# A change to a kernel

A Trainium2 kernel in Tile for eight cores. Each change is traced through the code before it is run; then its result is given, and at the end why.

## The inputs

The reference program's inputs, by name, type and shape, before any split over the cores:

~~~text
x: bfloat16 [2708, 128]
adj: bfloat16 [2708, 2708]
L0_gnn_Wq: bfloat16 [128, 128]
L0_gnn_bq: bfloat16 [128]
L0_gnn_Wk: bfloat16 [128, 128]
L0_gnn_bk: bfloat16 [128]
L0_gnn_Wv: bfloat16 [128, 128]
L0_gnn_bv: bfloat16 [128]
L0_gnn_Ws: bfloat16 [128, 128]
L0_gnn_bs: bfloat16 [128]
L0_gnn_Wb: bfloat16 [384, 1]
L1_gnn_msg_w: bfloat16 [128, 256]
L1_gnn_msg_b: bfloat16 [128]
L1_gnn_upd_w: bfloat16 [128, 256]
L1_gnn_upd_b: bfloat16 [128]
L1_gnn_ln_w: bfloat16 [128]
L1_gnn_ln_b: bfloat16 [128]
~~~

## The kernel

This version passes the check below. Parts that the changes do not touch are left out, as marked.

~~~python
import numpy as np
import ml_dtypes
from concourse import mybir
import concourse.bass as bass
N = 2708
D = 128
NP = 8
R = 113
CS = 341
NT = NP * CS
NB = 11
G = NT // NB
GP = CS // NB
TT = 13
NPS = 5
SL = TT * 128
KT = [(0, 5), (5, 9), (9, 13)]
GRP = [([0], 0, 5, 636), ([1, 2], 5, 13, 1020)]
# ... lines 19 to 21 left out
Alu = mybir.AluOpType
Act = mybir.ActivationFunctionType
AX = mybir.AxisListType
F32 = mybir.dt.float32
F16 = mybir.dt.float16
BF = mybir.dt.bfloat16
I32 = mybir.dt.int32
U32 = mybir.dt.uint32
U16 = mybir.dt.uint16
def input_shard_spec():
    return {}
def _consts():
# ... lines 34 to 45 left out
    kk = np.concatenate([np.arange(b - a) for a, b in KT])
    f32[:, 88:101] = p[:, None] + 128 * kk[None, :]
# ... lines 48 to 52 left out
def pieces(a, b):
    return [(o, min(512, b - o)) for o in range(a, b, 512)]
def kernel(tc, ins, outs):
    nc = tc.nc
    V, S, P, PE, SY = nc.vector, nc.scalar, nc.gpsimd, nc.tensor, nc.sync
# ... lines 58 to 61 left out
    with tc.sbuf_pool(name="w", bufs=1) as w, tc.sbuf_pool(name="wk", bufs=2) as wk, \
            tc.psum_pool(name="ps", bufs=1) as ps:
        def psum(tag, shape, dt=F32, bufs=1):
            return ps.tile(shape, dt, name=tag, tag=tag, bufs=bufs)
# ... lines 66 to 69 left out
        xo = w.tile([128, 3, D], BF, name="xo")
        S.dma_start(out=bc[:], in_=db[:, :])
        P.memset(xs[64:96, 2, 512:1024], 0.0)
        P.memset(xo[96:128, :, :], 0.0)
        pid = SY.partition_id()
        SY.dma_start(out=adjt[0][0:R, 0:N], in_=adj[bass.DynSlice(pid, R, 24), :])
        SY.dma_start(out=adjt[1][0:R, 0:N], in_=adj[bass.DynSlice(pid + 8, R, 24), :])
# ... lines 77 to 83 left out
        for t in range(3):
            n = R if t < 2 else 112
            SY.dma_start(out=xo[0:n, t, :], in_=x[bass.DynSlice(pid + 8 * t, n, 24), :])
        SY.dma_start(out=xo[112:113, 2, :], in_=x[bass.DynSlice(lastrow, 1), :])
        Wq = w.tile([128, 2, D], BF, name="Wqs")
        Wk = w.tile([128, D], BF, name="Wk")
        Wv = w.tile([128, D], BF, name="Wv")
        brow = w.tile([1, 5, D], BF, name="brow")
# ... lines 92 to 94 left out
        for k, nm in enumerate(["L0_gnn_bq", "L0_gnn_bs"]):
            SY.dma_start(out=brow[0:1, k, :], in_=ins[nm][:].rearrange("(o f) -> o f", o=1))
        bkc16 = w.tile([128, 1], BF, name="bkc16")
        SY.dma_start(out=bkc16[:], in_=ins["L0_gnn_bk"][:].rearrange("(f o) -> f o", o=1))
        SY.dma_start(out=Wv[:], in_=ins["L0_gnn_Wv"][:, :])
        SY.dma_start(out=brow[0:1, 2, :], in_=ins["L0_gnn_bv"][:].rearrange("(o f) -> o f", o=1))
        Wb3 = w.tile([128, 3, D], BF, name="Wb3")
        SY.dma_start(out=Wb3[:], in_=ins["L0_gnn_Wb"][:, :].rearrange("(k f) o -> (o k) f", k=3).partition_broadcast(128))
        mw = w.tile([128, 256], BF, name="mw")
        uw = w.tile([128, 256], BF, name="uw")
        SY.dma_start(out=mw[:], in_=ins["L1_gnn_msg_w"][:, :])
        SY.dma_start(out=uw[:], in_=ins["L1_gnn_upd_w"][:, :])
        for k, nm in ((3, "L1_gnn_msg_b"), (4, "L1_gnn_upd_b")):
            SY.dma_start(out=brow[0:1, k, :], in_=ins[nm][:].rearrange("(o f) -> o f", o=1))
        lnw = w.tile([128, 2, D], BF, name="lnw")
        SY.dma_start(out=lnw[:, 0, :], in_=ins["L1_gnn_ln_w"][:].partition_broadcast(128))
        SY.dma_start(out=lnw[:, 1, :], in_=ins["L1_gnn_ln_b"][:].partition_broadcast(128))
        pidc = w.tile([128, 1], F32, name="pidc")
        SY.dma_start(out=pidc[:], in_=did[bass.DynSlice(pid, 1), :].rearrange("a b -> (a b)").partition_broadcast(128))
        ident = bc[:, 0:128]
# ... lines 115 to 125 left out
        dum = w.tile([128, 512], BF, name="dum")
        V.memset(dum[:], 0.0)
        sm = ps.tile([128, 512], F32, name="sm")
        pk = ps.tile([128, 512], F32, name="pk")
        pk2 = ps.tile([128, 512], F32, name="pk2")
        pdum = psum("pf", [128, 512], F32, NPS)
        for _ in range(13):
            PE.matmul(pdum[:], dum[:, 0:128], dum[:], start=True, stop=True)
        S.preload_act_table_set("natural_log_exp_and_others")
        for t in range(3):
            V.memset(adjt[t][:, N:NT], 0.0)
        capt = w.tile([128, G], F16, name="capt")
        V.memset(capt[:], CAP - 40.0)
        magic = w.tile([128, 2], F32, name="magic")
        V.memset(magic[:, 0:1], MAGIC)
        V.memset(magic[:, 1:2], -MAGIC)
        onesb = w.tile([1, 128], BF, name="onesb")
        V.memset(onesb[:], 1.0)
        iE0 = w.tile([128, 640], F16, name="iE0")
        P.iota(iE0[:], [[1, 640]], base=0, channel_multiplier=0, allow_small_or_imprecise_dtypes=True)
        iE = w.tile([128, 640], F16, name="iE")
        V.tensor_scalar(iE[:], iE0[:], 0.5, None, Alu.add)
        xT = w.tile([128, NP, CS], BF, name="xT")
        P.memset(xT[:, :, 339:341], 0.0)
# ... lines 150 to 161 stand in the diff
        for t in range(3):
            E = (KT[t][1] - KT[t][0]) * 128
            P.memset(st[t][:, E:E + 1], 1.0)
        wsb = [w.tile([128, G + 1], F16, name=f"wsb{t}") for t in range(3)]
        R2 = [w.tile([128, G + 1], F16, name=f"R2{t}") for t in range(3)]
        for t in range(3):
            P.memset(wsb[t][:, 0:1], 0.0)
            P.memset(R2[t][:, 0:1], 0.0)
        sid = w.tile([128, NB + 1, 128], F16, name="sid")
        for b in range(NB):
            V.tensor_scalar(sid[:, b, :], ident, float(2048 + 2 ** b if b else 2048), None, Alu.mult)
        V.tensor_copy(sid[:, NB, :], ident)
        halfr = w.tile([1, 128 + G], F16, name="halfr")
# ... lines 175 to 180 stand in the diff
            pd = psum("pf", [128, 512], F32, NPS)
            for _ in range(n):
                PE.matmul(pd[:], dum[:, 0:128], dum[:], start=True, stop=True)
        def table(q0):
            pt = psum("pf", [128, 2, 512], BF, NPS)
            for q in range(2):
                for ct in range(3):
                    n = 128 if ct < 2 else 83
                    PE.transpose(pt[:, q, ct * 128:ct * 128 + n], xs[0:n, ct, (q0 + q) * 128:(q0 + q + 1) * 128],
                                 ident[0:n, 0:n])
            (S.copy if q0 < 4 else V.tensor_copy)(xT[:, q0:q0 + 2, 0:339], pt[:, :, 0:339])
        ST = w.tile([128, SL], F16, name="ST")
        Sm = w.tile([128, TT, 128], BF, name="Sm")
        idxw = w.tile([128, TT * 8], U16, name="idxw")
        Gs = w.tile([128, TT], F32, name="Gs")
        V2 = w.tile([128, TT], F32, name="V2")
        bs = w.tile([128, TT], F32, name="bs")
        ro = w.tile([128, TT, 2], F32, name="ro")
        tot = w.tile([128, 3], F16, name="tot")
        offs = w.tile([128, 3, 3], F32, name="offs")
        R1 = [w.tile([128, 512], F16, name=f"R1{t}") for t in range(3)]
        mask = [w.tile([128, NT], BF, name=f"mask{t}") for t in range(3)]
        def pkv(t):
            return pk2[:, 0:G] if t == 2 else pk[:, t * 256:t * 256 + G]
        clt = [w.tile([128, 640], F16, name=f"cl{t}") for t in range(3)]
        def masks(t):
            V.tensor_scalar(mask[t][0:R, :], adjt[t][0:R, :], 0.0, None, Alu.not_equal)
        def words(t, a=0, b=NB + 2):
            mv = mask[t][0:R, :].rearrange("p (c q) -> p q c", q=8)
            for i in range(a, b):
                if i == 0:
                    PE.matmul(pkv(t), halfr[0:1, 0:128], halfr[0:1, 128:128 + G], start=True, stop=False)
                else:
                    PE.matmul(pkv(t), sid[0:R, i - 1, :], mv[:, :, (i - 1) % NB::NB], start=False, stop=(i == NB + 1))
        def counts(t):
            mf = wk.tile([128, G], F32, name="mf")
            S.activation(mf[:], pkv(t), Act.Identity, bias=magic[:, 0:1], scale=1.0 / 2048)
            with nc.allow_low_precision(reason="counts are integers, exact up to the slot capacity"):
                S.activation(R2[t][:, 1:G + 1], mf[:], Act.Identity, bias=magic[:, 1:2], accum_out=tot[:, t:t + 1])
            P.tensor_scalar(offs[:, t, 2:3], tot[:, t:t + 1], 0.5, None, Alu.mult)
        def prefix(t):
            PE.matmul(sm[:, 2 * t:2 * t + 1], tri, tot[:, t:t + 1], start=True, stop=True)
            PE.matmul(sm[:, 2 * t + 1:2 * t + 2], tri1, tot[:, t:t + 1], start=True, stop=True)
            V.tensor_scalar(offs[:, t, 0:2], sm[:, 2 * t:2 * t + 2], CAP, -CAP, Alu.min, Alu.max)
            P.tensor_copy(R1[t][:, 0:1], offs[:, t, 0:1])
            P.tensor_copy(R3[:, t, 1:2], offs[:, t, 0:1])
        def dist(t):
            k0, k1 = KT[t]
            E = (k1 - k0) * 128
            cl = clt[t]
            S.activation(cl[:, 0:E], iE[:, 0:E], Act.Abs, bias=offs[:, t, 1:2])
        def select(t):
            k0, k1 = KT[t]
            E = (k1 - k0) * 128
            V.tensor_tensor_scan(R1[t][:, 1:G], capt[:, 0:G - 1], R2[t][:, 1:G], offs[:, t, 0:1], Alu.min, Alu.add)
            V.tensor_scalar(ST[:, k0 * 128:k1 * 128], clt[t][:, 0:E], offs[:, t, 2:3], None, Alu.is_lt)
        def starts(t):
            E = (KT[t][1] - KT[t][0]) * 128
            P.tensor_scalar(st[t][:, 0:E], iE0[:, 0:E], offs[:, t, 0:1], None, Alu.is_equal)
        def diffs(t):
            V.scalar_tensor_tensor(wsb[t][:, 1:G + 1], pkv(t), 1.0 / 2048, R2[t][:, 1:G + 1], Alu.mult, Alu.subtract)
            V.tensor_tensor(R1[t][:, G:2 * G], wsb[t][:, 1:G + 1], wsb[t][:, 0:G], Alu.subtract)
        def fetch(t, a, b):
            for k in range(a, b):
                lh = ST[:, k * 128:(k + 1) * 128]
                pf = psum("pf", [128, 512], F32, NPS)
                PE.matmul(pf[:, 0:2 * G], lh, R1[t][:, 0:2 * G], start=True, stop=False)
                PE.matmul(pf[:, G:2 * G], lh, R2[t][:, 0:G], start=False, stop=True)
                sg = wk.tile([128, G], BF, name="sg", bufs=3)
                S.activation(sg[:], pf[:, 0:G], Act.Sign, bias=ebias[:, k:k + 1], scale=-1.0,
                             accum_out=Gs[:, k:k + 1])
                jk = wk.tile([128, G], BF, name="jk")
                V.scalar_tensor_tensor(jk[:], sg[:], 1.0, pf[:, G:2 * G], Alu.add, Alu.mult,
                                       accum_out=V2[:, k:k + 1])
        def rowof(t):
            k0, k1 = KT[t]
            for k in range(k0, k1):
                PE.matmul(sm[:, 8 + 2 * k:10 + 2 * k], ST[:, k * 128:(k + 1) * 128], R3[:, t, :], start=True, stop=True)
            V.tensor_copy(ro[:, k0:k1, :], sm[:, 8 + 2 * k0:8 + 2 * k1].rearrange("p (t c) -> p t c", c=2))
        def decode(grp):
            tiles, k0, k1, gn = grp
            T = k1 - k0
            sl = slice(k0, k1)
            Vi = wk.tile([128, 8], I32, name="Vi")
            V.tensor_scalar(Vi[:, 0:T], V2[:, sl], 1024.0, 1023.5, Alu.mult, Alu.add)
            kin = wk.tile([128, 8], F32, name="kin")
            V.tensor_tensor(kin[:, 0:T], ecol[:, sl], ro[:, sl, 1], Alu.subtract)
            yield
            cx = wk.tile([128, 8], I32, name="cx")
            V.tensor_scalar(cx[:, 0:T], Vi[:, 0:T], 11, None, Alu.arith_shift_right)
            bits = wk.tile([128, 8, NB], I32, name="bits")
            V.tensor_tensor(bits[:, 0:T, :], Vi[:, 0:T].unsqueeze(2).to_broadcast([128, T, NB]),
                            shf[:, 0:T, :], Alu.logical_shift_right)
            yield
            V.tensor_scalar(bits[:, 0:T, :], bits[:, 0:T, :], 1, None, Alu.bitwise_and)
            V.tensor_tensor(kin[:, 0:T], kin[:, 0:T], cx[:, 0:T], Alu.subtract)
            yield
            cb_ = wk.tile([128, 8, NB], F32, name="cb_")
            V.tensor_tensor_scan(cb_[:, 0:T, :].rearrange("p t b -> p (t b)"), nfirst[:, 0:T * NB],
                                 bits[:, 0:T, :].rearrange("p t b -> p (t b)"), 0.0, Alu.mult, Alu.add)
            yield
            V.tensor_tensor(cb_[:, 0:T, :], cb_[:, 0:T, :], kin[:, 0:T].unsqueeze(2).to_broadcast([128, T, NB]),
                            Alu.is_le)
            yield
            V.tensor_reduce(bs[:, sl], cb_[:, 0:T, :], AX.X, Alu.add)
            yield
            jf = wk.tile([128, 8], F16, name="jf")
            V.scalar_tensor_tensor(jf[:, 0:T], Gs[:, sl], NB * 0.5, bs[:, sl], Alu.mult, Alu.add)
            yield
            rw = wk.tile([128, 8, 8], F16, name="rw")
            V.tensor_tensor(rw[:, 0:T, :], jf[:, 0:T].unsqueeze(2).to_broadcast([128, T, 8]),
                            blk.unsqueeze(1).to_broadcast([128, T, 8]), Alu.mult)
            yield
            pw = sm[:, 40 + k0 * 8:40 + k1 * 8]
            PE.matmul(pw[:, 0:T * 8], wrapm, rw[:, 0:T, :].rearrange("p t q -> p (t q)"), start=True, stop=True)
            V.tensor_scalar(idxw[:, k0 * 8:k1 * 8], pw[:, 0:T * 8], float(NB * (G - 2) // 2), float(NT - 1),
                            Alu.add, Alu.min)
        def gather(grp, table):
            tiles, k0, k1, gn = grp
            P.indirect_copy(xe[:, k0 * 128:k0 * 128 + gn, :], table[:].rearrange("p q (c o) -> p (q c) o", o=1),
                            idxw[:, k0 * 8:k1 * 8], True)
        P.tensor_copy(R3[:, :, 0], rid.to_broadcast([128, 3]))
        Qs = w.tile([128, SL], F16, name="Qs")
# ... lines 304 to 310 stand in the diff
                PE.transpose(pt[:, t * 128:(t + 1) * 128], xo[:, t, :], ident)
            S.copy(xoT[:].rearrange("p t f -> p (t f)"), pt[:, 0:384])
        def queries():
            for a, dst in ((0, qs), (1, xr)):
                pq = psum("pf", [128, 4, 128], F32, NPS)
                PE.matmul(pq[:, 0:3, :], onesb[:], brow[0:1, a:a + 1, :].to_broadcast([1, 3, D]), start=True, stop=False)
                for t in range(3):
                    PE.matmul(pq[:, t, :], xoT[:, t, :], Wq[:, a, :], start=False, stop=(t == 2))
# ... lines 319 to 328 stand in the diff
            for t in tiles:
                a, b = KT[t]
                for (o, n) in pieces(a * 128, b * 128):
                    pq = psum("pf", [128, 512], F32, NPS)
                    PE.matmul(pq[:, 0:n], qs[:, t, :], ST[:, o:o + n], start=True, stop=True)
                    S.copy(Qs[:, o:o + n], pq[:, 0:n])
        M, E = 96, 640
        brk = w.tile([M, E], F32, name="brk")
        def breaks():
            for (o, n) in pieces(0, E):
                pb = psum("pf", [128, 512], F32, NPS)
                mm = []
                for t in range(3):
                    Et = (KT[t][1] - KT[t][0]) * 128
                    f1 = min(o + n, Et)
                    if f1 > o:
                        mm.append((mkw[:, 68 - 32 * t:68 - 32 * t + M], st[t][:, o:f1], slice(0, f1 - o)))
                    r0 = max(o, E - Et)
                    lo, m = E - o - n + 1, o + n - r0
                    mm.append((mkw[:, 64 - 32 * t:64 - 32 * t + M], st[t][:, lo:lo + m][:, ::-1], slice(r0 - o, n)))
                for i, (lh, rh, sl) in enumerate(mm):
                    PE.matmul(pb[0:M, sl], lh, rh, start=(i == 0), stop=(i == len(mm) - 1))
                S.copy(brk[:, o:o + n], pb[0:M, 0:n])
        def onehot(grp):
            tiles, k0, k1, gn = grp
            for k in range(k0, k1, 4):
                m = min(4, k1 - k)
                pt = psum("pf", [128, 8, 128], F16, NPS)
                for j in range(m):
                    PE.transpose(pt[:, j, :], ST[:, (k + j) * 128:(k + j + 1) * 128], sid[:, NB, :])
                S.copy(Sm[:, k:k + m, :], pt[:, 0:m, :])
        bkc = w.tile([128, 1], F32, name="bkc")
        P.tensor_copy(bkc[:], bkc16[:])
        w13 = w.tile([128, D], F32, name="w13")
        w23 = w.tile([128, D], F32, name="w23")
# ... lines 364 to 371 stand in the diff
            V.tensor_tensor(xx[:], xo[:], xr[:], Alu.add)
        x1 = w.tile([128, 3, D], F32, name="x1")
        x1b = w.tile([128, 3, D], BF, name="x1b")
        SC = float(1.0 / np.sqrt(32.0))
        mv0 = w.tile([128, 3, 2], F32, name="mv0")
        rs0 = w.tile([128, 3], F32, name="rs0")
        xeT = xe[:].rearrange("p e o -> p (e o)")
        pr = w.tile([128, SL], BF, name="pr")
        fb = w.tile([M, E], F32, name="fb")
# ... lines 381 to 388 stand in the diff
            for (o, n) in pieces(grp[1] * 128, grp[2] * 128):
                pkk = psum("pf", [128, 512], F32, NPS)
                PE.matmul(pkk[:, 0:n], Wk[:], xeT[:, o:o + n], start=True, stop=True)
                V.scalar_tensor_tensor(pr[:, o:o + n], pkk[:, 0:n], bkc[:], Qs[:, o:o + n], Alu.add, Alu.mult)
        def values(k0, k1):
            for k in range(k0, k1, 4):
                m = min(4, k1 - k)
                pvp = psum("pf", [128, 512], F32, NPS)
                for j in range(m):
                    PE.matmul(pvp[:, j * 128:(j + 1) * 128].rearrange("p (c h) -> p c h", h=4), onesb[:], bvT,
                              start=(j == 0), stop=False)
# ... lines 400 to 406 stand in the diff
                pl = psum("pf", [128, 512], F32, NPS)
                mm = []
                for t in range(3):
                    s0, Et = KT[t][0] * 128, (KT[t][1] - KT[t][0]) * 128
                    f1 = min(o + n, Et)
                    if f1 > o:
                        mm.append((bow[:, 68 - 32 * t:68 - 32 * t + M], pr[:, s0 + o:s0 + f1], slice(0, f1 - o)))
                    r0 = max(o, E - Et)
                    lo, m = E - o - n, o + n - r0
                    mm.append((bow[:, 64 - 32 * t:64 - 32 * t + M], pr[:, s0 + lo:s0 + lo + m][:, ::-1], slice(r0 - o, n)))
# ... lines 417 to 436 stand in the diff
            for t in range(3):
# ... lines 438 to 469 stand in the diff
            st6 = w.tile([128, 3, 6], F32, name="st6")
            for t in range(3):
                V.scalar_tensor_tensor(y[:, t, :], y[:, t, :], z[:, t:t + 1], xx[:, t, :], Alu.mult, Alu.add)
            for t in range(3):
                V.bn_stats(st6[:, t, :], y[:, t, :])
            for t in range(3):
                V.bn_aggr(mv0[:, t, :], st6[:, t, :])
            S.activation(rs0[:], mv0[:, :, 1], Act.Ln, bias=epsc[:])
            S.activation(rs0[:], rs0[:], Act.Exp, scale=-0.5)
            for t in range(3):
# ... lines 480 to 488 stand in the diff
        def edgepos():
            gi = w.tile([128, TT], I32, name="gi")
            V.tensor_scalar(gi[:], Gs[:], 0.5, float(G // 2 - 1), Alu.mult, Alu.add)
            pj = w.tile([128, TT], I32, name="pj")
            V.tensor_scalar(pj[:], gi[:], 1058.0, None, Alu.mult)
            yield
            V.tensor_scalar(pj[:], pj[:], 15, None, Alu.arith_shift_right)
            cj = w.tile([128, TT], F32, name="cj")
            V.scalar_tensor_tensor(cj[:], pj[:], -float(GP), gi[:], Alu.mult, Alu.add)
            yield
            V.scalar_tensor_tensor(cj[:], cj[:], float(NB), bs[:], Alu.mult, Alu.add)
            V.scalar_tensor_tensor(cj[:], cj[:], 8.0, pj[:], Alu.mult, Alu.add)
            yield
            V.tensor_scalar(cj[:], cj[:], float(N - 1), None, Alu.min)
            ir = w.tile([128, TT], F32, name="ir")
            V.tensor_scalar(ir[:], ro[:, :, 0], 24.0, pidc[:], Alu.mult, Alu.add)
            yield
            for t in range(3):
                a, b = KT[t]
                V.tensor_scalar(ir[:, a:b], ir[:, a:b], float(8 * t - 24), 0.0, Alu.add, Alu.max)
            V.tensor_scalar(ir[:], ir[:], float(N - 1), None, Alu.min)
            yield
            V.scalar_tensor_tensor(fi[:], ir[:], float(N), cj[:], Alu.mult, Alu.add)
        ae = w.tile([128, TT], BF, name="ae")
        def indirect():
            for k in range(TT):
                P.indirect_dma_start(out=ae[:, k:k + 1], out_offset=None,
                                     in_=adj[:, :].rearrange("a b -> (a b)").rearrange("(a o) -> a o", o=1),
                                     in_offset=bass.IndirectOffsetOnAxis(ap=fi[:, k:k + 1], axis=0))
        Sa = w.tile([128, TT, 128], BF, name="Sa")
        aef = w.tile([128, TT], F32, name="aef")
        def wsum():
            for (_, k0, k1, gn) in GRP:
# ... lines 522 to 538 stand in the diff
                PE.matmul(pmb[:, t * 128:(t + 1) * 128], onesb[:], brow[0:1, 3, :], start=False, stop=True)
            S.copy(ss[:].rearrange("p t f -> p (t f)"), pmb[:, 0:384])
# ... lines 541 to 561 stand in the diff
                phs.append(ph)
# ... lines 563 to 599 stand in the diff
            nt = t1 - t0
            with tc.collective(replica_groups=[list(range(8))], shared_outs=[ev[:, t0:t1]], sems=1) as cc:
                (recv,) = cc.sems
                cc.remote_dma_broadcast_einops(ev[:, t0:t1], yo[0:R, t0:t1], remote_sem=recv, repeat="R p t f -> S p t R f")
                cc.wait_inc(recv, 16, acquire=[ev[:, t0:t1]])
            SY.dma_start(out=out[0:2688, :].rearrange("(r t q) c -> r t (q c)", t=3, q=8)[:, t0:t1, :],
                         in_=ev[0:112, t0:t1].rearrange("p t q f -> p t (q f)"))
            a = 2688 + 8 * t0
            n = min(2688 + 8 * t1, N) - a
            SY.dma_start(out=out[a:a + n, :].rearrange("(o a) c -> o (a c)", o=1),
                         in_=ev[112:113, t0:t1].rearrange("p t q f -> p (t q f)")[:, 0:n * D])
        ET = mybir.EngineType
        with tc.manual_schedule(engines={ET.PE, ET.DVE, ET.Activation, ET.Pool}):
            masks(0)
            words(0)
            counts(0)
            masks(1)
            words(1, 0, 7)
            prefix(0)
            words(1, 7)
            dist(0)
            masks(2)
            counts(1)
            diffs(0)
            select(0)
# ... lines 625 to 639 left out
            fetch(0, 3, 4)
            select(2)
            fetch(0, 4, 5)
            rowof(0)
            for q0 in range(0, NP, 2):
                table(q0)
            dA = decode(GRP[0])
            next(dA)
            for k in range(5, 9):
                fetch(1, k, k + 1)
                next(dA)
            rowof(1)
            for k in range(9, 12):
                fetch(2, k, k + 1)
                next(dA)
            for _ in dA:
                pass
            gather(GRP[0], xT)
            fetch(2, 12, 13)
            rowof(2)
            own()
            queries()
            qedge(GRP[0])
            warm(2)
# ... lines 664 to 704 stand in the diff
~~~

## The check

Each version is built for the chip and then run in the instruction-level simulator with its race detector on. The run must end, and the outputs must be finite and agree with the reference within bounds. A version can fail by a data race, a semaphore race, a deadlock, NaN or inf, wrong values, a read of memory that it has not written, or a refusal by the build. The simulator fills memory that was never written with NaN and refuses most reads of bytes that still belong to an earlier tile. Tile gives a tile its slot at its first write; tiles of one tag take their slots in the order in which the code first writes them, while other ready work may be reordered; a deadlock over slots is found when the kernel is built.

## Change 1, to the kernel above

~~~diff
--- before.py
+++ after.py
@@ -150,12 +150,12 @@
         xe = w.tile([128, SL, 1], BF, name="xe")
         for (_, k0, k1, gn) in GRP:
             P.memset(xe[:, k0 * 128 + gn:k1 * 128, :], 0.0)
-        mhalf = w.tile([128, 2], F32, name="mhalf")
+        mhalf = w.tile([128, 3], F32, name="mhalf")
         P.memset(mhalf[:], -0.5)
         epsc = w.tile([128, 1], F32, name="epsc")
         P.memset(epsc[:], 1e-5)
-        x1oT = w.tile([128, CS], BF, name="x1oT")
-        P.memset(x1oT[:, 339:341], 0.0)
+        x1oT = w.tile([64, CS, 2], BF, name="x1oT")
+        P.memset(x1oT[:, 339:341, :], 0.0)
         x1c = w.tile([128, 3, 128], BF, name="x1c")
         P.memset(x1c[:, :, R:128], 0.0)
         st = [w.tile([128, 648], BF, name=f"st{t}") for t in range(3)]
@@ -175,6 +175,8 @@
         P.memset(halfr[0:1, 0:128], -1023.5)
         P.memset(halfr[0:1, 128:128 + G], 1.0)
         R3 = w.tile([128, 3, 2], F16, name="R3")
+        idx2 = w.tile([128, 57], U16, name="idx2")
+        V.memset(idx2[:], 0.0)
         idf = w.tile([128, 96], F32, name="idf")
         V.tensor_copy(idf[:], ident[:, 0:96])
         def warm(n):
@@ -304,7 +306,7 @@
         xoT = w.tile([128, 3, 128], BF, name="xoT")
         qs = w.tile([128, 3, D], F16, name="qs")
         xr = w.tile([128, 3, D], F32, name="xr")
-        wT = w.tile([128, 4, D], BF, name="wT")
+        wT = w.tile([128, 5, D], BF, name="wT")
         def own():
             pt = psum("pf", [128, 1024], BF, NPS)
             for t in range(3):
@@ -319,10 +321,11 @@
                 S.copy(dst[:], pq[:, 0:3, :])
         def weights():
             pt = psum("pf", [128, 1024], BF, NPS)
-            for k in range(4):
-                src = (mw if k < 2 else uw)[:, (k % 2) * 128:(k % 2) * 128 + 128]
-                PE.transpose(pt[:, k * 128:(k + 1) * 128], src, ident)
-            S.copy(wT[:].rearrange("p t f -> p (t f)"), pt[:, 0:512])
+            for i, src in enumerate((mw[:, 0:128], uw[:, 0:128], uw[:, 128:256])):
+                PE.transpose(pt[:, i * 128:(i + 1) * 128], src, ident)
+            for f in range(2):
+                PE.transpose(pt[:, (3 + f) * 128:(4 + f) * 128], mwd[:, f, :], ident)
+            S.copy(wT[:].rearrange("p t f -> p (t f)"), pt[:, 0:640])
         Qs = w.tile([128, SL], F16, name="Qs")
         def qedge(grp):
             tiles, k0, k1, gn = grp
@@ -364,8 +367,24 @@
         zx = w.tile([128, 3], F32, name="zx")
         xx = w.tile([128, 3, D], F32, name="xx")
         P.tensor_tensor(w13[:], Wb3[:, 0, :], Wb3[:, 2, :], Alu.add)
+        wvm = w.tile([128, 2, D], F32, name="wvm")
+        wvz = w.tile([128, 4], BF, name="wvz")
+        bvz = w.tile([1, 4], BF, name="bvz")
+        w13h = w13[:].rearrange("p (c h) -> p h c", h=4)
+        P.tensor_tensor(wvm[:, 0, :].rearrange("p (h c) -> p h c", h=4), Wv[:].rearrange("p (h c) -> p h c", h=4),
+                        w13h, Alu.mult)
+        P.tensor_tensor(wvm[0:1, 1, :].rearrange("p (h c) -> p h c", h=4),
+                        brow[0:1, 2, :].rearrange("p (h c) -> p h c", h=4), w13h[0:1], Alu.mult)
         P.tensor_tensor(w23[:], Wb3[:, 1, :], Wb3[:, 2, :], Alu.subtract)
         jk2 = w.tile([128, 3, D], F32, name="jk2")
+        mwd = w.tile([128, 2, 128], BF, name="mwd")
+        for f in range(2):
+            P.tensor_copy(mwd[:, f, :].rearrange("p (r c) -> p r c", r=2),
+                          mw[:, 128 + 64 * f:192 + 64 * f].unsqueeze(1).to_broadcast([128, 2, 64]))
+        def vz():
+            with nc.allow_low_precision(reason="bf16 weights of the gate"):
+                V.tensor_reduce(wvz[:], wvm[:, 0, :].rearrange("p (h c) -> p h c", h=4), AX.X, Alu.add)
+                V.tensor_reduce(bvz[:], wvm[0:1, 1, :].rearrange("p (h c) -> p h c", h=4), AX.X, Alu.add)
         def xrdot():
             for t in range(3):
                 V.scalar_tensor_tensor(jk2[:, t, :], xr[:, t, :], 1.0, w23[:], Alu.mult, Alu.mult, accum_out=zx[:, t:t + 1])
@@ -381,8 +400,8 @@
         fr = w.tile([M, E], F32, name="fr")
         ls = w.tile([128, TT, 4], F32, name="ls")
         d1 = w.tile([128, TT, 4], F32, name="d1")
-        Vs = w.tile([128, TT, 128], BF, name="Vs")
-        pv = w.tile([128, TT, 132], BF, name="pv")
+        Vs = w.tile([128, TT, 132], BF, name="Vs")
+        pv = w.tile([128, TT, 136], BF, name="pv")
         WvT = Wv[:].rearrange("f (h c) -> f c h", h=4)
         bvT = brow[0:1, 2, :].rearrange("o (h c) -> o c h", h=4)
         def product(grp):
@@ -400,7 +419,14 @@
                 for j in range(m):
                     PE.matmul(pvp[:, j * 128:(j + 1) * 128].rearrange("p (c h) -> p c h", h=4),
                               xeT[:, (k + j) * 128:(k + j + 1) * 128], WvT, start=False, stop=(j == m - 1))
-                S.copy(Vs[:, k:k + m, :], pvp[:, 0:m * 128].rearrange("p (k f) -> p k f", f=128))
+                S.copy(Vs[:, k:k + m, 0:128], pvp[:, 0:m * 128].rearrange("p (k f) -> p k f", f=128))
+        def gates():
+            zc = sm[:, 224:224 + 4 * TT]
+            PE.matmul(zc.rearrange("p (k h) -> p k h", h=4), onesb[:], bvz[:].unsqueeze(1).to_broadcast([1, TT, 4]),
+                      start=True, stop=False)
+            for k in range(TT):
+                PE.matmul(zc[:, 4 * k:4 * k + 4], xeT[:, k * 128:(k + 1) * 128], wvz[:], start=False, stop=(k == TT - 1))
+            S.copy(Vs[:, :, 128:132], zc.rearrange("p (k h) -> p k h", h=4))
         def logits():
             prev = BIG
             for (o, n) in pieces(0, E):
@@ -417,20 +443,19 @@
                 for i, (lh, rh, sl) in enumerate(mm):
                     PE.matmul(pl[0:M, sl], lh, rh, start=(i == 0), stop=(i == len(mm) - 1))
                 V.tensor_tensor_scan(fb[:, o:o + n], brk[:, o:o + n], pl[0:M, 0:n], prev, Alu.add, Alu.max)
+                S.copy(fr[:, E - o - n:E - o], fb[:, o:o + n][:, ::-1])
                 prev = fb[:, o + n - 1:o + n]
             for k in range(TT):
                 PE.matmul(sm[:, 160 + 4 * k:164 + 4 * k], pr[:, k * 128:(k + 1) * 128], bow[:, 68:72], start=True, stop=True)
             S.copy(ls[:], sm[:, 160:160 + 4 * TT].rearrange("p (t h) -> p t h", h=4))
         def maxima():
-            S.copy(fr[:], fb[:, ::-1])
             pmf = psum("pf", [128, 512], F32, NPS)
             pmr = psum("pf", [128, 512], F32, NPS)
             vf = pmf[:, 0:5 * M].rearrange("p (k c) -> p k c", c=M)
             vr = pmr[:, 0:5 * M].rearrange("p (k c) -> p k c", c=M)
             for k in range(5):
                 PE.transpose(vf[:, k, :], fb[:, k * 128:(k + 1) * 128], idf[0:M, 0:M])
-            for k in range(5):
-                PE.transpose(vr[:, k, :], fr[:, k * 128:(k + 1) * 128], idf[0:M, 0:M])
+                PE.transpose(vr[:, 4 - k, :], fr[:, (4 - k) * 128:(5 - k) * 128], idf[0:M, 0:M])
             for t in range(3):
                 a, b = KT[t]
                 V.tensor_tensor(d1[:, a:b, :], ls[:, a:b, :], vf[:, 0:b - a, 32 * t:32 * t + 4], Alu.subtract)
@@ -438,32 +463,32 @@
                 a, b = KT[t]
                 V.tensor_tensor(ls[:, a:b, :], ls[:, a:b, :], vr[:, 0:b - a, 32 * t + 4:32 * t + 8], Alu.subtract)
             V.tensor_tensor(d1[:], d1[:], ls[:], Alu.min)
-            S.activation(pv[:, :, 128:132], d1[:], Act.Exp, scale=SC)
+            S.activation(pv[:, :, 132:136], d1[:], Act.Exp, scale=SC)
         def attend():
             for t in range(3):
                 a, b = KT[t]
-                V.tensor_tensor(pv[:, a:b, 0:128].rearrange("p k (c h) -> p k c h", h=4),
+                V.tensor_tensor(pv[:, a:b, 0:132].rearrange("p k (c h) -> p k c h", h=4),
                                 Vs[:, a:b, :].rearrange("p k (c h) -> p k c h", h=4),
-                                pv[:, a:b, 128:132].unsqueeze(2).to_broadcast([128, b - a, 32, 4]), Alu.mult)
+                                pv[:, a:b, 132:136].unsqueeze(2).to_broadcast([128, b - a, 33, 4]), Alu.mult)
                 for k in range(a, b):
-                    PE.matmul(pk[:, t * 132:t * 132 + 132], Sm[:, k, :], pv[:, k, :], start=(k == a), stop=(k == b - 1))
+                    PE.matmul(pk[:, t * 136:t * 136 + 136], Sm[:, k, :], pv[:, k, :], start=(k == a), stop=(k == b - 1))
         def update0():
-            pav = pk[:, 0:396].rearrange("p (t f) -> p t f", f=132)
+            pav = pk[:, 0:408].rearrange("p (t f) -> p t f", f=136)
             den = w.tile([128, 3, 4], F32, name="den")
-            V.tensor_scalar(den[:], pav[:, :, 128:132], 1e-30, None, Alu.max)
+            V.tensor_scalar(den[:], pav[:, :, 132:136], 1e-30, None, Alu.max)
             V.reciprocal(den[:], den[:])
             ob = w.tile([128, 3, D], F32, name="ob")
-            V.tensor_tensor(ob[:].rearrange("p t (c h) -> p t c h", h=4),
-                            pav[:, :, 0:128].rearrange("p t (c h) -> p t c h", h=4),
-                            den[:].unsqueeze(2).to_broadcast([128, 3, 32, 4]), Alu.mult)
+            zz = w.tile([128, 3, 4], F32, name="zz")
+            V.tensor_tensor(zz[:], pav[:, :, 128:132], den[:], Alu.mult)
             z = w.tile([128, 3], F32, name="z")
-            jk = w.tile([128, 3, D], F32, name="jk3")
-            for t in range(3):
-                V.scalar_tensor_tensor(jk[:, t, :], ob[:, t, :], 1.0, w13[:], Alu.mult, Alu.mult, accum_out=z[:, t:t + 1])
+            V.tensor_reduce(z[:], zz[:], AX.X, Alu.add)
             V.tensor_tensor(z[:], z[:], zx[:], Alu.add)
             V.tensor_scalar(z[:], z[:], 80.0, None, Alu.min)
             S.activation(z[:], z[:], Act.Exp)
             y = w.tile([128, 3, D], F32, name="y")
+            V.tensor_tensor(ob[:].rearrange("p t (c h) -> p t c h", h=4),
+                            pav[:, :, 0:128].rearrange("p t (c h) -> p t c h", h=4),
+                            den[:].unsqueeze(2).to_broadcast([128, 3, 32, 4]), Alu.mult)
             V.tensor_tensor(y[:], ob[:], xr[:], Alu.subtract)
             V.tensor_scalar(z[:], z[:], 1.0, None, Alu.add)
             V.reciprocal(z[:], z[:])
@@ -480,9 +505,11 @@
                 V.tensor_scalar(x1b[:, t, :], y[:, t, :], mv0[:, t, 0:1], rs0[:, t:t + 1], Alu.subtract, Alu.mult)
             pt = psum("pf", [128, 1024], BF, NPS)
             for t in range(3):
-                PE.transpose(pt[:, t * 128:(t + 1) * 128], x1b[:, t, :], ident)
-            S.copy(x1oT[:, 0:339].rearrange("p (r t) -> p t r", t=3),
-                   pt[:, 0:384].rearrange("p (t r) -> p t r", r=128)[:, :, 0:R])
+                for f in range(2):
+                    PE.transpose(pt[0:64, (3 * f + t) * 128:(3 * f + t + 1) * 128], x1b[:, t, f * 64:f * 64 + 64], ident)
+            for f in range(2):
+                (S.copy, V.tensor_copy)[f](x1oT[:, 0:339, f].rearrange("p (r t) -> p t r", t=3),
+                       pt[0:64, f * 384:f * 384 + 384].rearrange("p (t r) -> p t r", r=128)[:, :, 0:R])
             for t in range(3):
                 V.tensor_scalar(x1[:, t, :], y[:, t, :], mv0[:, t, 0:1], rs0[:, t:t + 1], Alu.subtract, Alu.mult)
         fi = w.tile([128, TT], U32, name="fi")
@@ -522,17 +549,31 @@
                 V.tensor_copy(aef[:, k0:k1], ae[:, k0:k1])
                 for k in range(k0, k1):
                     V.tensor_scalar(Sa[:, k, :], Sm[:, k, :], aef[:, k:k + 1], None, Alu.mult)
-        x1T = w.tile([128, NP, CS], BF, name="x1T")
+        x1T = w.tile([128, NP, CS * 2], BF, name="x1T")
         def exchange():
-            with tc.collective(replica_groups=[list(range(8))], shared_outs=[x1T[:]], sems=1) as cc:
+            with tc.collective(replica_groups=[list(range(8))], shared_outs=[x1T[0:64]], sems=1) as cc:
                 (recv,) = cc.sems
-                cc.remote_dma_broadcast_einops(x1T[:], x1oT[:], remote_sem=recv, repeat="R p f -> S p R f")
-                cc.wait_inc(recv, 16, acquire=[x1T[:]])
+                cc.remote_dma_broadcast_einops(x1T[0:64], x1oT[:].rearrange("p c f -> p (c f)"), remote_sem=recv,
+                                               repeat="R p f -> S p R f")
+                cc.wait_inc(recv, 16, acquire=[x1T[0:64]])
+        xg = w.tile([128, 899, 1], U32, name="xg")
+        def lists():
+            V.tensor_copy(idx2[0:64, 0:56], idxw[0:64, 0:56])
+            V.tensor_copy(idx2[64:128, 0:48], idxw[64:128, 56:104])
+        def doubled():
+            V.tensor_copy(x1T[64:128, 0:6, :], x1T[0:64, 0:6, :])
+            S.copy(x1T[64:128, 6:8, :], x1T[0:64, 6:8, :])
+        def regather():
+            P.indirect_copy(xg[:], x1T[:].rearrange("p q c -> p (q c)").bitcast(U32).rearrange("p (c o) -> p c o", o=1),
+                            idx2[:], True)
         ss = w.tile([128, 3, D], F16, name="ss")
         yo = w.tile([128, 3, D], BF, name="yo")
         x1p = w.tile([128, 3, D], F32, name="x1p")
         def own1():
-            V.tensor_copy(x1c[:, :, 0:R], x1oT[:, 0:339].rearrange("p (r t) -> p t r", t=3))
+            pt = psum("pf", [128, 1024], BF, NPS)
+            for t in range(3):
+                PE.transpose(pt[:, t * 128:(t + 1) * 128], x1b[:, t, :], ident)
+            S.copy(x1c[:, :, 0:R], pt[:, 0:384].rearrange("p (t r) -> p t r", r=128)[:, :, 0:R])
             pmb = psum("pf", [128, 512], F32, NPS)
             for t in range(3):
                 PE.matmul(pmb[:, t * 128:(t + 1) * 128], x1c[:, t, :], wT[:, 0, :], start=True, stop=False)
@@ -541,21 +582,20 @@
             V.tensor_tensor(x1p[:], x1[:], lnw[:, 1:2, :].to_broadcast([128, 3, D]), Alu.add)
         mv1 = w.tile([128, 3, 2, 2], F32, name="mv1")
         rs1 = w.tile([128, 3, 2], F32, name="rs1")
-        def norm(h, nt, ts, c):
-            for i in range(nt):
-                st6 = wk.tile([128, 6], F32, name="st61")
-                V.bn_stats(st6[:], h[:, i, :])
-                V.bn_aggr(mv1[:, ts.start + i, c, :], st6[:])
-            tmp = wk.tile([128, 2], F32, name="ve")
-            V.tensor_scalar(tmp[:, 0:nt], mv1[:, ts, c, 1], 1e-5, None, Alu.add)
-            P.tensor_tensor(rs1[:, ts, c], tmp[:, 0:nt], mhalf[:, 0:nt], Alu.pow)
-        def layer1(grp):
-            tiles, k0, k1, gn = grp
-            nt, T = len(tiles), k1 - k0
-            s0, s1 = k0 * 128, k1 * 128
-            ts = slice(tiles[0], tiles[0] + nt)
-            g = wk.tile([128, 8, D], BF, name="g")
-            parts = [(t, o, n) for t in tiles for (o, n) in pieces(KT[t][0] * 128, KT[t][1] * 128)]
+        g = w.tile([128, TT, D], BF, name="g")
+        h = w.tile([128, 3, D], F32, name="h")
+        agt = w.tile([128, 3, D], BF, name="agt")
+        parts = [(t, o, n) for t in range(3) for (o, n) in pieces(KT[t][0] * 128, KT[t][1] * 128)]
+        def norm(tiles, c):
+            st6 = wk.tile([128, 3, 6], F32, name="st61")
+            ts = slice(tiles[0], tiles[-1] + 1)
+            for t in tiles:
+                V.bn_stats(st6[:, t, :], h[:, t, :])
+            for t in tiles:
+                V.bn_aggr(mv1[:, t, c, :], st6[:, t, :])
+            V.tensor_scalar(rs1[:, ts, c], mv1[:, ts, c, 1], 1e-5, None, Alu.add)
+            P.tensor_tensor(rs1[:, ts, c], rs1[:, ts, c], mhalf[:, ts], Alu.pow)
+        def sender():
             phs = []
             for (t, o, n) in parts:
                 ph = psum("pf", [128, 512], F32, NPS)
@@ -563,37 +603,40 @@
                 for j, k in enumerate(range(o // 128, (o + n) // 128)):
                     PE.matmul(ph[:, j * 128:j * 128 + 128], ST[:, k * 128:(k + 1) * 128], ss[:, t, :],
                               start=(j == 0), stop=False)
-            yield
+            pu = psum("pf", [128, 512], F32, NPS)
+            PE.matmul(pu[:, 0:384].rearrange("p (t f) -> p t f", f=128), onesb[:],
+                      brow[0:1, 4:5, :].to_broadcast([1, 3, D]), start=True, stop=False)
+            for t in range(3):
+                PE.matmul(pu[:, t * 128:(t + 1) * 128], x1c[:, t, :], wT[:, 1, :], start=False, stop=False)
+            return phs, pu
+        def messages(phs):
+            xgv = xg[:].rearrange("p e o -> p (e o)").bitcast(BF).rearrange("p (e f) -> p e f", f=2)
             for (t, o, n), ph in zip(parts, phs):
                 for j, k in enumerate(range(o // 128, (o + n) // 128)):
-                    PE.matmul(ph[:, j * 128:j * 128 + 128], xeT[:, k * 128:(k + 1) * 128], wT[:, 1, :],
-                              start=False, stop=(j == n // 128 - 1))
-                S.activation(g[:].rearrange("p t f -> p (t f)")[:, o - s0:o - s0 + n], ph[:, 0:n], Act.Gelu)
-            h = wk.tile([128, 2, D], F32, name="h")
-            pu = psum("pf", [128, 512], F32, NPS)
-            PE.matmul(pu[:, 0:nt * 128].rearrange("p (t f) -> p t f", f=128), onesb[:],
-                      brow[0:1, 4:5, :].to_broadcast([1, nt, D]), start=True, stop=False)
-            for i, t in enumerate(tiles):
-                PE.matmul(pu[:, i * 128:(i + 1) * 128], x1c[:, t, :], wT[:, 2, :], start=False, stop=False)
-            for i, t in enumerate(tiles):
+                    q, kk = (slice(0, 64), k) if k < 7 else (slice(64, 128), k - 7)
+                    for f in range(2):
+                        PE.matmul(ph[:, j * 128:j * 128 + 128], xgv[q, kk * 128:(kk + 1) * 128, f], wT[q, 3 + f, :],
+                                  start=False, stop=(f == 1 and j == n // 128 - 1))
+                S.activation(g[:].rearrange("p t f -> p (t f)")[:, o:o + n], ph[:, 0:n], Act.Gelu)
+        def aggregate(tiles, pu):
+            for t in tiles:
                 a, b = KT[t]
-                pg = psum("pf", [128, 512], F32, NPS)
                 for k in range(a, b):
-                    PE.matmul(pg[:, 0:128], g[:, k - k0, :], Sa[:, k, :], start=(k == a), stop=(k == b - 1))
-                ag = wk.tile([128, 128], BF, name="ag")
-                V.tensor_copy(ag[:], pg[:, 0:128])
-                PE.matmul(pu[:, i * 128:(i + 1) * 128], ag[:], wT[:, 3, :], start=False, stop=(i == nt - 1))
-            S.activation(h[:, 0:nt, :], pu[:, 0:nt * 128].rearrange("p (t f) -> p t f", f=128), Act.Gelu)
-            yield
-            V.tensor_tensor(h[:, 0:nt, :], h[:, 0:nt, :], x1[:, ts, :], Alu.add)
-            norm(h, nt, ts, 0)
-            for i, t in enumerate(tiles):
-                V.scalar_tensor_tensor(h[:, i, :], h[:, i, :], mv1[:, t, 0, 0:1], lnw[:, 0, :], Alu.subtract, Alu.mult)
-            for i, t in enumerate(tiles):
-                V.scalar_tensor_tensor(h[:, i, :], h[:, i, :], rs1[:, t, 0:1], x1p[:, t, :], Alu.mult, Alu.add)
-            norm(h, nt, ts, 1)
-            for i, t in enumerate(tiles):
-                V.tensor_scalar(yo[:, t, :], h[:, i, :], mv1[:, t, 1, 0:1], rs1[:, t, 1:2], Alu.subtract, Alu.mult)
+                    PE.matmul(pk2[:, t * 128:t * 128 + 128], g[:, k, :], Sa[:, k, :], start=(k == a), stop=(k == b - 1))
+                V.tensor_copy(agt[:, t, :], pk2[:, t * 128:t * 128 + 128])
+                PE.matmul(pu[:, t * 128:(t + 1) * 128], agt[:, t, :], wT[:, 2, :], start=False, stop=(t == 2))
+        def tail(tiles, pu):
+            ts = slice(tiles[0], tiles[-1] + 1)
+            S.activation(h[:, ts, :], pu[:, tiles[0] * 128:tiles[-1] * 128 + 128].rearrange("p (t f) -> p t f", f=128), Act.Gelu)
+            V.tensor_tensor(h[:, ts, :], h[:, ts, :], x1[:, ts, :], Alu.add)
+            norm(tiles, 0)
+            for t in tiles:
+                V.scalar_tensor_tensor(h[:, t, :], h[:, t, :], mv1[:, t, 0, 0:1], lnw[:, 0, :], Alu.subtract, Alu.mult)
+            for t in tiles:
+                V.scalar_tensor_tensor(h[:, t, :], h[:, t, :], rs1[:, t, 0:1], x1p[:, t, :], Alu.mult, Alu.add)
+            norm(tiles, 1)
+            for t in tiles:
+                V.tensor_scalar(yo[:, t, :], h[:, t, :], mv1[:, t, 1, 0:1], rs1[:, t, 1:2], Alu.subtract, Alu.mult)
         ev = w.tile([R, 3, NP, D], BF, name="ev")
         def finish(grp):
             t0, t1 = grp[0][0], grp[0][-1] + 1
@@ -664,41 +707,37 @@
             for _ in decode(GRP[1]):
                 pass
             gather(GRP[1], xT)
+            product(GRP[0])
             ep = edgepos()
-            breaks()
-            onehot(GRP[0])
-            product(GRP[0])
             for _ in ep:
                 pass
             indirect()
+            vz()
+            xrdot()
+            breaks()
+            onehot(GRP[0])
             qedge(GRP[1])
             values(0, 5)
             onehot(GRP[1])
-            xrdot()
             product(GRP[1])
             logits()
+            gates()
             values(5, 13)
             warm(3)
             maxima()
             weights()
             warm(2)
+            lists()
             attend()
             update0()
+            exchange()
             own1()
-            exchange()
             wsum()
-            mA = layer1(GRP[0])
-            mB = layer1(GRP[1])
-            gather(GRP[1], x1T)
-            gather(GRP[0], x1T)
-            next(mB)
-            next(mA)
-            next(mB)
-            warm(4)
-            next(mA)
-            for _ in mB:
-                pass
-            finish(GRP[1])
-            for _ in mA:
-                pass
-            finish(GRP[0])
+            phs, pu = sender()
+            doubled()
+            regather()
+            warm(8)
+            messages(phs)
+            aggregate([0, 1, 2], pu)
+            tail([0, 1, 2], pu)
+            finish(([0, 1, 2], 0, 0, 0))
~~~

### Trace

1. Hunks in order.
 - `mhalf` is widened to 3, `x1oT` becomes [64, CS, 2], and `idx2` [128,57] U16 is new and zeroed.
 - `wT` grows to 5 blocks, and `weights` transposes five blocks in one `pf` tile.
 - `wvm`, `wvz`, `bvz`, `mwd` and `vz` are new.
 - `Vs` is 132 wide and `pv` 136. `gates` uses `sm[:,224:276]`.
 - `logits` fills `fr` by piece, and `maxima` reverses its second set of transposes.
 - `attend` and `update0` use a `pk` stride of 136. `update0` writes the split `x1oT`.
 - `x1T` doubles in width, with 64 partitions exchanged. `lists`, `doubled`, `regather` and `xg` are new.
 - `own1` transposes `x1b` itself.
 - `layer1` becomes `sender`, `messages`, `aggregate` and `tail`. `g`, `h` and `agt` move to `w`, and `pk2` takes the aggregate.
 - The main sequence is reordered, with `warm(8)` between `regather()` and `messages(phs)`.

2. Gate algebra. `WvT` puts Wv column h*32+c at output position c*4+h, and the old dot product used `w13` at that same position. `wvm[f,h,c]` multiplies Wv[h*32+c] by `w13h[h,c]` = w13[c*4+h]. Reducing over c gives one column per head, as `zz` times `den` needs. `bvz` reads only row 0 of slot 1, and that row is written. Values agree.

3. `gates` in bank `sm`. Used columns are 0..5, 8..33, 40..143, 160..211 and now 224..275 (224+52=276), which are disjoint. The bias matmul has `start=True` and clears bits for the whole bank. Is another group open there? Every other `sm` matmul is `start=True, stop=True`, and PE matmuls complete in program order, so nothing is mid-accumulation; data is kept when bits are cleared. Closed.

4. `attend`: 3*136 = 408 columns, within 512. The multiply views 132 as 33 groups of 4 on both sides. Exp writes 132:136 and the denominator reads 132:136.

5. `fr`. Piece (0,512) writes fr[128:640] from reversed fb[0:512]; piece (512,128) writes fr[0:128]. All 640 columns are written before the transposes of `maxima`. The blocks 4-k for k=0..4 cover all five.

6. Message split. `mwd[:,f,r*64+c]` = mw[:,128+64f+c], so after transpose wT[64r+c,3+f,:] holds feature 64f+c on both halves. `x1oT[c,col,f]` is feature 64f+c. The table read as U32 has 8*341 = 2728 words, and `idxw` is capped at NT-1 = 2727. `idx2` holds 57*16 = 912 entries against 899 gathered; column 56, and columns 48..56 of the upper half, are the memset zeros. Low tiles 0..6 take 7*8 = 56 columns; tiles 7..12 take columns 56..103, 48 of them. `doubled` fills partitions 64..127 for all eight q before `regather`. No unwritten byte is read.

7. Row tiles. In `messages` the part of t=1 covers k=5..8 in one `ph`. k=6 contracts over partitions 0..63 and k=7 over 64..127, both into one PSUM bank and all its quadrants. The Trainium skill's PSUM page says that different row tiles must not access one bank at the same time and that software must order them. TensorE queue order alone does not, since tiles in different row groups run concurrently. This is a real hazard on the chip; it can be reported only in a run that must first be built.

8. `pf` slots. `NPS = 5`, and with `sm`, `pk`, `pk2` all 8 banks are taken, so `pf` has exactly five. In `sender`, `parts` is t0: (0,512),(512,128); t1: (640,512); t2: (1152,512). That makes four `ph` tiles, each first written by the ST matmuls, and all kept in `phs`. Then `pu = psum("pf", ...)` is written by its bias matmul with `start=True`. Five tiles are live on return, provided earlier ones are released: own1's `pt` is read by `S.copy(x1c...)` and `pmb` by `S.copy(ss...)`, both ahead in program order, so they are.

9. Then come `doubled()` (V and S), `regather()` (Pool) and `warm(8)`. Its body is `pd = psum("pf", [128, 512], F32, NPS)`, then eight matmuls into `pd[:]`. The first is the sixth `pf` tile's first write. Which slot can it take? ph0..ph3 are released after the Gelu activation in `messages`; `pu` after `tail`. Both need matmuls in `messages` and `aggregate`, and those are written later on PE.

10. Could PE run the `messages` matmuls first? The sequence stands inside `tc.manual_schedule(engines={ET.PE, ET.DVE, ET.Activation, ET.Pool})`, so PE keeps the code's order: the `warm(8)` matmul waits for a slot, the `messages` matmuls wait behind it, the Gelu waits for them, and the slot waits for the Gelu. That is a cycle on every schedule with that order. Only if the builder moved ready PE work past the blocked write would it open.

11. Comparison with the removed order. There, `next(mB)` and `next(mA)` wrote 2+2 `ph`. The second `next(mB)` ran B's messages, freeing two, took `pu` and two passing `pg` tiles, and only then came `warm(4)`: two `ph` of A live, and B's `pu` readable by the preceding Gelu. A slot was always reachable. The new order has lost that margin. The other new users stay low: `maxima` holds two tiles, `weights` one, and `warm(3)` and `warm(2)` meet slots whose readers are already ahead.

12. `aggregate` and `tail`. `pk2` takes 384 columns; its earlier counts use ended long before. `mhalf[:, 0:3]` is now wide enough. `finish` with t0=0, t1=3 gives a=2688 and n=min(2712,2708)-2688=20, as the output needs.

13. Weighing: the row-tile overlap of step 7 is possible, and only in a run. The slot cycle of steps 8 to 10 follows from the written PE order and is met when the kernel is built. The forecast is a deadlock over `pf` slots at `warm(8)`, with the doubt resting on how strictly the manual schedule holds PE to order.

Verdict before the run: it deadlocks (chance of passing: 9 in 100).

### Result

The version deadlocked.

~~~text
concourse.bass_interp.DeadlockException: Deadlock detected!
Tile pf_952 (needed by I-953, InstMatmult from kernel.py::185) is waiting for a slot of tag 'pf' (without tag= or offset=, a tile's tag is its name) of pool 'ps' (bufs=5); all of that tag's slots are held by pf_927, pf_932, pf_934, pf_939, pf_944.
If the tiles on a line above must be live at the same time, raise bufs= for their tag or give some of them another tag.
Core 0, ins I-954, InstMatmult from kernel.py::185 deadlocked waiting for instruction I-953, InstMatmult from kernel.py::185 to start in instruction I-954
Core 0, ins I-955, InstMatmult from kernel.py::185 deadlocked waiting for instruction I-954, InstMatmult from kernel.py::185 to start in instruction I-955
Core 0, ins I-961, InstMatmult from kernel.py::618 deadlocked waiting for instruction I-960, InstMatmult from kernel.py::185 to start in instruction I-961
Core 0, ins I-962, InstMatmult from kernel.py::618 deadlocked waiting for instruction I-961, InstMatmult from kernel.py::618 to start in instruction I-962
Core 0, ins I-963, InstMatmult from kernel.py::618 deadlocked waiting for instruction I-962, InstMatmult from kernels/tile_own_5
~~~

## Trying a fix

Steps 8 to 10 found it: pf_927, pf_932, pf_934, pf_939 are the four `ph`, pf_944 is `pu`, and pf_952 is the `pd` of `warm(8)`, needed by I-953. `pu` can leave `pf`; bank `pk` is free after `update0`. The message is cut.

~~~diff
--- before.py
+++ after.py
@@ -604,5 +604,5 @@
                     PE.matmul(ph[:, j * 128:j * 128 + 128], ST[:, k * 128:(k + 1) * 128], ss[:, t, :],
                               start=(j == 0), stop=False)
-            pu = psum("pf", [128, 512], F32, NPS)
+            pu = pk
             PE.matmul(pu[:, 0:384].rearrange("p (t f) -> p t f", f=128), onesb[:],
                       brow[0:1, 4:5, :].to_broadcast([1, 3, D]), start=True, stop=False)
~~~

Four `ph` then leave one of five `pf` slots for `pd`, and nothing later takes `pf`. `pu` needs 384 of the 512 columns of `pk`, whose last readers in `update0` come earlier and depend on nothing in `sender`. The aggregate starts its groups in `pk2`, so no clear hits the open group. The remaining risk is a fault hidden until now: the row tiles of step 7 or the new 899-entry gather. Chance of passing: 82 in 100.

The patched version failed with a data race.

~~~text
concourse.bass_interp.WorkerRaceCondition: Worker process crashed during simulation: 1 (exit code 1), 2 (exit code 1), 3 (exit code 1), 4 (exit code 1), 5 (exit code 1), 6 (exit code 1), 7 (exit code 1), 8 (exit code 1)
Worker 1 raised bass_rust.PsumBankConflict: PSUM bank conflict (core 0): PE WRITE(pf_934) and the earlier PE WRITE(pf_934) both use PSUM bank 6, partitions 0-31, and nothing orders them: the earlier instruction is PE instruction #624 and engine PE is only synchronized with PE instructions through #546. PSUM collision: two Tensor Engine matmuls from different row tiles (stationary operands at SBUF partitions 0 and 64, tiling mode 64x128) write the same PSUM bank quadrant (partitions 0-127 and 0-127) without ordering. The PE array runs different row tiles of one tiling mode concurrently; on trn2 [cut]
[cut]
~~~

### A second try, on top of the first

The deadlock is gone and hid a second fault, the one of step 7. The message, cut in two places, names two PE writes of pf_934 in bank 6 from SBUF partitions 0 and 64. pf_934 is the second kept `ph` pair's first tile: t=1, k=5..8. `k < 7` selects `slice(0, 64)` for k=5 and 6, and `slice(64, 128)` for k=7 and 8, so two row tiles write one bank, and only queue order stands between them. A repair needs one row tile per bank. Contracting all 128 partitions, with the unwanted half of the weights zero, supplies it and keeps the 899-entry gather; moving the split to a bank boundary would lengthen the gather. `mwd` then holds four blocks, `wT` seven.

~~~diff
--- before.py
+++ after.py
@@ -307,5 +307,5 @@
         qs = w.tile([128, 3, D], F16, name="qs")
         xr = w.tile([128, 3, D], F32, name="xr")
-        wT = w.tile([128, 5, D], BF, name="wT")
+        wT = w.tile([128, 7, D], BF, name="wT")
         def own():
             pt = psum("pf", [128, 1024], BF, NPS)
@@ -324,7 +324,7 @@
             for i, src in enumerate((mw[:, 0:128], uw[:, 0:128], uw[:, 128:256])):
                 PE.transpose(pt[:, i * 128:(i + 1) * 128], src, ident)
-            for f in range(2):
+            for f in range(4):
                 PE.transpose(pt[:, (3 + f) * 128:(4 + f) * 128], mwd[:, f, :], ident)
-            S.copy(wT[:].rearrange("p t f -> p (t f)"), pt[:, 0:640])
+            S.copy(wT[:].rearrange("p t f -> p (t f)"), pt[:, 0:896])
         Qs = w.tile([128, SL], F16, name="Qs")
         def qedge(grp):
@@ -378,8 +378,9 @@
         P.tensor_tensor(w23[:], Wb3[:, 1, :], Wb3[:, 2, :], Alu.subtract)
         jk2 = w.tile([128, 3, D], F32, name="jk2")
-        mwd = w.tile([128, 2, 128], BF, name="mwd")
-        for f in range(2):
-            P.tensor_copy(mwd[:, f, :].rearrange("p (r c) -> p r c", r=2),
-                          mw[:, 128 + 64 * f:192 + 64 * f].unsqueeze(1).to_broadcast([128, 2, 64]))
+        mwd = w.tile([128, 4, 128], BF, name="mwd")
+        P.memset(mwd[:], 0.0)
+        for r in range(2):
+            P.tensor_copy(mwd[:, 2 * r:2 * r + 2, 64 * r:64 * r + 64],
+                          mw[:, 128:256].rearrange("p (f c) -> p f c", f=2))
         def vz():
             with nc.allow_low_precision(reason="bf16 weights of the gate"):
@@ -614,7 +615,7 @@
             for (t, o, n), ph in zip(parts, phs):
                 for j, k in enumerate(range(o // 128, (o + n) // 128)):
-                    q, kk = (slice(0, 64), k) if k < 7 else (slice(64, 128), k - 7)
+                    r, kk = (0, k) if k < 7 else (1, k - 7)
                     for f in range(2):
-                        PE.matmul(ph[:, j * 128:j * 128 + 128], xgv[q, kk * 128:(kk + 1) * 128, f], wT[q, 3 + f, :],
+                        PE.matmul(ph[:, j * 128:j * 128 + 128], xgv[:, kk * 128:(kk + 1) * 128, f], wT[:, 3 + 2 * r + f, :],
                                   start=False, stop=(f == 1 and j == n // 128 - 1))
                 S.activation(g[:].rearrange("p t f -> p (t f)")[:, o:o + n], ph[:, 0:n], Act.Gelu)
~~~

Every message matmul now spans all rows, so no pair of 64-row tiles meets in a bank. The zero half adds exact zeros provided the other half of `xg` is finite; for kk=6 its upper half comes from the zero indices of `idx2`, thus from written table words. Seven bf16 blocks are 896 columns of the 1024-column `pt`, and SBUF grows by 1 KiB per partition. A third fault in the unproven tail or gather remains possible. Chance of passing: 82 in 100.

The patched version passed the check.

The run confirms both cures together: `pu` in `pk`, and the zero-padded `wT`. No run tested the padding alone, and the patched version was not run on a chip. "A repair needs one row tile per bank" is too strict: an ordering between the matmuls of the two row tiles would also remove the race. "moving the split to a bank boundary would lengthen the gather" is not true of every such repair: the `ph` tiles could be regrouped to break at k=7, with the 899 entries kept.

## Why change 1 failed

Tiles of one tag that are live together must fit its `bufs`, and under `tc.manual_schedule` PE cannot pass a blocked write to reach the matmuls that would free a slot. This follows from `NPS = 5`, the written order and the first message. Before the change, B's messages freed two `ph` before `warm(4)`.

A second rule decides the second run: matmuls of different row tiles of one tiling mode may not write one PSUM bank quadrant without ordering, as the Trainium skill's PSUM page also has it, and queue order does not supply that ordering. Before the change each message matmul contracted all 128 partitions of `xeT`, so no two such row tiles met in a bank.

On a chip. The build stops while the instructions are being ordered, so no program exists and nothing reaches a chip.

The trace in hindsight. The forecast of a deadlock was right. Steps 8 to 10 decided it, and the message settles step 10's doubt, since I-961 waits behind I-960. Recounted: 3 + 5 = 8 banks, four parts plus `pu`, 224 + 52 = 276, 3*136 = 408, 8*341 = 2728, 57*16 = 912. The removed order in step 11 also holds: two `ph` of A and B's `pu` at `warm(4)`, hence free slots.

Step 7 is right about the hazard too. The deadlock hid its fault, and the run of the first patch reported it. The patched version contracts all 128 partitions in each message matmul, so its `ph` tiles no longer mix the two row tiles.

To carry over. When a change keeps several tiles of one tag live across a call, count them against the tag's `bufs`, and check whether a filler such as `warm`, placed before their readers on an engine held to code order, takes one slot more. When it splits a contraction over partition halves, check also that matmuls of different halves never write one PSUM bank quadrant unordered.
